# A change to a kernel

A Trainium2 kernel in Tile for eight cores. Each change is traced through the code before it is run; then its result is given, and at the end why.

## The inputs

From the reference program:

~~~python
kernel_name = 'mk_adaln_d1_jaxref_r8_21106e'
~~~

The reference program's inputs, by name, type and shape, before any split over the cores:

~~~text
L0_attn_x: bfloat16 [8, 256, 128]
L0_attn_Wq: bfloat16 [8, 128, 128]
L0_attn_bq: bfloat16 [8, 128]
L0_attn_Wk: bfloat16 [8, 128, 128]
L0_attn_bk: bfloat16 [8, 128]
L0_attn_Wv: bfloat16 [8, 128, 128]
L0_attn_bv: bfloat16 [8, 128]
L0_attn_Wo: bfloat16 [8, 128, 128]
L0_attn_bo: bfloat16 [8, 128]
L0_attn_ln1_s: bfloat16 [8, 128]
L0_attn_ln1_b: bfloat16 [8, 128]
L0_attn_Wf1: bfloat16 [8, 128, 512]
L0_attn_bf1: bfloat16 [8, 512]
L0_attn_Wf2: bfloat16 [8, 512, 128]
L0_attn_bf2: bfloat16 [8, 128]
L0_attn_ln2_s: bfloat16 [8, 128]
L0_attn_ln2_b: bfloat16 [8, 128]
L0_ffn_router_w: bfloat16 [128, 8]
L0_ffn_gate_w: bfloat16 [8, 128, 128]
L0_ffn_up_w: bfloat16 [8, 128, 128]
L0_ffn_down_w: bfloat16 [8, 128, 128]
L0_ffn_shared_gate_w: bfloat16 [128, 256]
L0_ffn_shared_up_w: bfloat16 [128, 256]
L0_ffn_shared_down_w: bfloat16 [256, 128]
L0_c: bfloat16 [8, 128]
L0_wmod: bfloat16 [128, 768]
~~~

## The kernel

This version passes the check below.

~~~python
from concourse import mybir
import concourse.bass as bass
A = mybir.AluOpType
F = mybir.ActivationFunctionType
F32 = mybir.dt.float32
BF = mybir.dt.bfloat16
FR = mybir.dt.float32r
F16 = mybir.dt.float16
NB = 8
def input_shard_spec():
    s = ("core_a", "core_b", "hbm")
    return {"L0_attn_x": (s, None, None), "L0_c": (s, None)}
def kernel(tc, ins, outs):
    nc = tc.nc
    out = outs[0]
    I = {k.replace("L0_attn_", "").replace("L0_ffn_", "").replace("L0_", ""): v for k, v in ins.items()}
    xin = ins["L0_attn_x"]
    V, S, P, T = nc.vector, nc.scalar, nc.gpsimd, nc.tensor
    E_ = mybir.EngineType
    order = tc.manual_schedule(engines={E_.PE, E_.Activation, E_.DVE, E_.Pool, E_.SP})
    with tc.sbuf_pool(name="w", bufs=1) as wp, tc.sbuf_pool(name="t", bufs=2) as tp, tc.psum_pool(name="ps", bufs=1) as pp:
        def sb(shape, dt, name):
            return wp.tile(shape, dt, name=name)
        order.__enter__()
        x_tm = sb([128, 2, 128], BF, "x_tm")
        nc.sync.dma_start(out=x_tm[:], in_=xin[0].rearrange("(p t) f -> p t f", t=2))
        ccol = sb([128, 1], BF, "ccol")
        nc.scalar.dma_start(out=ccol[:], in_=I["c"][:, :].rearrange("o f -> f o"))
        zz = sb([128, 512], BF, "zz")
        V.memset(zz[:], 0.0)
        lnt = sb([128, 128], BF, "lnt")
        V.memset(lnt[:], 0.0)
        lnq = sb([128, 128], BF, "lnq")
        V.memset(lnq[:], 0.0)
        wmod = sb([128, 768], BF, "wmod")
        nc.sync.dma_start(out=wmod[:], in_=I["wmod"][:, :])
        first = sb([128, 4, 128], BF, "first")
        for j, n in enumerate(("Wk", "Wq", "Wv", "Wo")):
            nc.sync.dma_start(out=first[:, j, :], in_=I[n][0])
        S.preload_act_table_set("exp_and_others")
        for j, n in enumerate(("bk", "bq", "bv")):
            nc.scalar.dma_start(out=lnq[32 * j:32 * j + 8, :], in_=I[n][:, :])
        ident = sb([128, 128], BF, "ident")
        P.memset(ident[:], 0.0)
        P.affine_select(out=ident[:], in_=ident[:], compare_op=A.not_equal, fill=1.0, base=0,
                        pattern=[[-1, 128]], channel_multiplier=1)
        BT = sb([128, 768], BF, "BT")
        V.memset(BT[:], 0.0)
        onm = sb([128, 128], BF, "onm")
        V.memset(onm[:], 1.0 / 128)
        onm32 = sb([128, 128], F32, "onm32")
        V.memset(onm32[:], 1.0 / 128)
        onmr = sb([128, 128], FR, "onmr")
        V.tensor_copy(onmr[:], onm[:])
        mhalf = sb([128, 1], F32, "mhalf")
        V.memset(mhalf[:], -0.5)
        epsz = sb([128, 1], F32, "epsz")
        V.memset(epsz[:], 1e-6)
        cen = sb([128, 128], BF, "cen")
        V.tensor_scalar(cen[:], ident[:], 1.0 / 128, None, A.subtract)
        id32 = sb([128, 128], F32, "id32")
        V.tensor_copy(id32[:], ident[:])
        cenr = sb([128, 128], FR, "cenr")
        V.tensor_copy(cenr[:], cen[:])
        cen32 = sb([128, 128], F32, "cen32")
        V.tensor_copy(cen32[:], cen[:])
        W = {}
        for n in ("Wk", "Wq", "Wv", "Wo"):
            W[n] = sb([128, NB, 128], F32, n)
        W["Wf1"] = sb([128, NB, 512], FR, "Wf1")
        W["Wf2"] = sb([128, NB, 4, 128], FR, "Wf2")
        first1 = sb([128, 512], BF, "first1")
        first2 = sb([128, 512], BF, "first2")
        nc.sync.dma_start(out=first1[:], in_=I["Wf1"][0])
        nc.sync.dma_start(out=first2[:].rearrange("p (j d) -> p j d", j=4), in_=I["Wf2"][0].rearrange("(p j) d -> p j d", j=4))
        boff = {"bf1": 256, "bo": 0, "bf2": 128}
        for n, o in boff.items():
            w = 512 if n == "bf1" else 128
            nc.sync.dma_start(out=BT[0:8, o:o + w], in_=I[n][:, :])
        Wb = sb([128, 3, NB, 128], BF, "Wb")
        for j, n in enumerate(("Wk", "Wq", "Wv")):
            nc.sync.dma_start(out=Wb[:, j], in_=I[n].rearrange("b d a -> d b a"))
        def load_block(n, lo, hi):
            if n == "Wf1":
                P.dma_start(out=W[n][:, lo:hi, :], in_=I[n][lo:hi].rearrange("b d a -> d b a"))
            elif n == "Wf2":
                P.dma_start(out=W[n][:, lo:hi], in_=I[n][lo:hi].rearrange("b (p j) d -> p b j d", j=4))
            else:
                P.dma_start(out=W[n][:, lo:hi, :], in_=I[n][lo:hi].rearrange("b d a -> d b a"))
        psK = pp.tile([128, 512], F32, name="psK")
        psQV = pp.tile([128, 512], F32, name="psQV")
        psF = [pp.tile([128, 512], F32, name=f"psF{h}") for h in range(2)]
        psO = [pp.tile([128, 512], F32, name=f"psO{h}") for h in range(2)]
        psL = [pp.tile([128, 512], F32, name=f"psL{h}") for h in range(2)]
        def hs(h):
            return slice(128 * h, 128 * h + 128)
        def bc(col, n):
            return col.to_broadcast([128, n])
        def mm(o, l, r, st, sp):
            T.matmul(o, l, r, start=st, stop=sp)
        def warm(bank, n):
            for _ in range(n):
                mm(bank[:], zz[:, 0:128], zz[:], True, True)
        warm(psK, 3)
        def set_eps(e):
            for h in range(2):
                V.memset(psL[h][:, 128:129], float((128 * e) ** 0.5))
        set_eps(1e-6)
        xT = sb([128, 256], BF, "xT")
        xT32 = sb([128, 256], F32, "xT32")
        st6 = sb([128, 2, 6], F32, "st6")
        mv = sb([128, 2, 2], F32, "mv")
        for h in range(2):
            mm(psO[h][:, 0:128], x_tm[:, h, :], ident[:], True, True)
        warm(psK, 2)
        for h in range(2):
            V.bn_stats(st6[:, h, :], x_tm[:, h, :])
        for h in range(2):
            V.bn_aggr(mv[:, h, :], st6[:, h, :])
        ve = sb([128, 2], F32, "ve")
        V.tensor_scalar(ve[:], mv[:, :, 1], 1e-5, None, A.add)
        r0 = sb([128, 2], F32, "r0")
        P.tensor_tensor(r0[:], ve[:], mhalf[:].to_broadcast([128, 2]), A.pow)
        for j, n in enumerate(("ln1_s", "ln1_b", "ln2_s", "ln2_b")):
            P.dma_start(out=lnt[8 * j:8 * j + 8, :], in_=I[n][:, :])
        for n in ("Wk", "Wq", "Wv", "Wo", "Wf1", "Wf2"):
            load_block(n, 1, 2)
        th = sb([128, 1], F32, "th")
        S.activation(th[:], ccol[:], F.Tanh, scale=0.5)
        for j, n in enumerate(("Wk", "Wq")):
            S.copy(W[n][:, 0, :], first[:, j, :])
        for h in range(2):
            V.tensor_copy(xT[:, hs(h)], psO[h][:, 0:128])
            mm(psF[h][:, 0:128], onm[:], xT[:, hs(h)], True, True)
        sc0 = sb([128, 1], F32, "sc0")
        V.scalar_tensor_tensor(sc0[:], th[:], 1.0, ccol[:], A.add, A.mult)
        scl = sb([128, 1], BF, "scl")
        V.tensor_scalar(scl[:], sc0[:], 0.5, None, A.mult)
        for j in range(6):
            mm(psQV[:, j:j + 1], wmod[:, 128 * j:128 * j + 128], scl[:], True, True)
        warm(psK, 1)
        for h in range(2):
            mm(psL[h][:, 384:512], bc(r0[:, h:h + 1], 128), id32[:], True, True)
        V.tensor_copy(xT32[:], xT[:])
        cs0 = sb([128, 256], F32, "cs0")
        for h in range(2):
            V.scalar_tensor_tensor(cs0[:, hs(h)], psF[h][:, 0:128], -1.0, xT32[:, hs(h)], A.mult, A.add)
        mod = sb([128, 6], F32, "mod")
        V.tensor_copy(mod[:], psQV[:, 0:6])
        onep = sb([128, 6], F32, "onep")
        V.tensor_scalar(onep[:], mod[:], 1.0, None, A.add)
        modb = sb([128, 6], BF, "modb")
        V.tensor_copy(modb[:], mod[:])
        bprev, bprevf = modb[:, 0:1], sb([128, 1], F32, "bprevf")
        V.tensor_copy(bprevf[:], bprev)
        bprevf = bprevf[:]
        xs = tp.tile([128, 256], F32, name="xs")
        for h in range(2):
            V.scalar_tensor_tensor(xs[:, hs(h)], cs0[:, hs(h)], onep[:, 1:2], psL[h][:, 384:512], A.mult, A.mult)
        S.preload_act_table_set("natural_log_exp_and_others")
        for n in range(3):
            mm(psO[1][:, 256 + n:257 + n], first[:, n, :], bprev, n == 0, n == 2)
        mm(psF[0][:, 256:384], lnq[:], ident[:, :], True, True)
        def project(i, x):
            for h in range(2):
                mm(psK[:, hs(h)], W["Wk"][:, i, :], x[:, hs(h)], True, True)
                mm(psQV[:, hs(h)], W["Wq"][:, i, :], x[:, hs(h)], True, True)
        project(0, xs)
        colq = sb([128, 3, 8], F32, "colq")
        V.tensor_copy(colq[:], psF[0][:, 256:352].rearrange("p (n i) -> p n i", n=3)[:, :, 0:8])
        colf = sb([128, 64], F32, "colf")
        bqa = sb([128, 3, 8], F32, "bqa")
        bq1a = sb([128, 3, 8], F32, "bq1a")
        nka = sb([128, 8], F32, "nka")
        def make_bias(src, sl):
            V.tensor_tensor(bqa[:, :, sl], src, colq[:, :, sl], A.add)
            V.tensor_scalar(nka[:, sl], bqa[:, 0, sl], -1.0, None, A.mult)
            V.tensor_scalar(bq1a[:, :, sl], bqa[:, :, sl], 1.0, None, A.add)
        def more_bias():
            make_bias(psO[1][:, 256:280].rearrange("p (n i) -> p n i", n=3)[:, :, 0:7], slice(1, 8))
        make_bias(psO[1][:, 256:259].unsqueeze(2), slice(0, 1))
        for j, n in ((2, "Wv"), (3, "Wo")):
            V.tensor_copy(W[n][:, 0, :], first[:, j, :])
        colb = sb([128, 64], BF, "colb")
        b1rs = sb([128, NB, 2], FR, "b1rs")
        def gates():
            mag = sb([128, 6], F32, "mag")
            V.scalar_tensor_tensor(mag[:], mod[:], -1.0, mod[:], A.mult, A.max)
            V.tensor_scalar(mag[:], mag[:], 0.25, None, A.max)
            sgn = sb([128, 6], F32, "sgn")
            V.tensor_scalar(sgn[:], mod[:], 0.0, 2.0, A.is_ge, A.mult)
            gate = sb([128, 6], F32, "gate")
            V.scalar_tensor_tensor(gate[:], sgn[:], -1.0, mag[:], A.add, A.mult)
            gab = sb([128, 6], BF, "gab")
            V.tensor_copy(gab[:], gate[:])
            sla = sb([128, 1], F32, "sla")
            V.tensor_tensor(sla[:], colf[:, 23:24], gate[:, 2:3], A.mult)
            bla = sb([128, 1], BF, "bla")
            V.tensor_tensor(bla[:], colf[:, 31:32], gate[:, 2:3], A.mult)
            blaf = sb([128, 1], F32, "blaf")
            V.tensor_copy(blaf[:], bla[:])
            return gab, sla, bla, blaf
        rw = sb([128, 8], BF, "rw")
        gw = sb([128, 10, 128], BF, "gw")
        uw = sb([128, 10, 128], BF, "uw")
        dw = sb([128, 10, 128], BF, "dw")
        dws = sb([128, 10, 128], BF, "dws")
        gbB = sb([128, 128], BF, "gbB")
        tri = sb([128, 8, 8], F32, "tri")
        late = []
        for n in ("Wk", "Wq", "Wv", "Wo", "Wf1", "Wf2"):
            late.append(lambda n=n: load_block(n, 2, 4))
        for n in ("Wk", "Wq", "Wv", "Wo", "Wf1", "Wf2"):
            late.append(lambda n=n: load_block(n, 4, 8))
        late.append(lambda: P.dma_start(out=rw[:], in_=I["router_w"][:, :]))
        late.append(lambda: P.dma_start(out=dw[:, 0:8, :], in_=I["down_w"].rearrange("e h f -> h e f")))
        late.append(lambda: P.dma_start(out=dw[:, 8:10, :], in_=I["shared_down_w"].rearrange("(e f) h -> f e h", e=2)))
        for t, n in ((gw, "gate"), (uw, "up")):
            late.append(lambda t=t, n=n: P.dma_start(out=t[:, 0:8, :], in_=I[n + "_w"].rearrange("e h f -> h e f")))
            late.append(lambda t=t, n=n: P.dma_start(out=t[:, 8:10, :], in_=I["shared_" + n + "_w"].rearrange("h (e f) -> h e f", e=2)))
        def load_more(k):
            for _ in range(k):
                if late:
                    late.pop(0)()
        tmv = [psL[h][:, 0:128] for h in range(2)]
        rbv = [psL[h][:, 384:512] for h in range(2)]
        mb1 = [psK[:, 256:384], psQV[:, 0:128]]
        mb2 = [psF[h][:, 0:128] for h in range(2)]
        fv = [psK[:, 0:128], psQV[:, 0:128]]
        pf = [[psF[0], psF[1]], [psO[0], psO[1]]]
        def ln_square(h):
            junk = tp.tile([128, 129], BF, name=f"junk{h}")
            var = tp.tile([128, 1], F32, name=f"var{h}")
            S.activation(junk[:], psL[h][:, 0:129], F.Square, scale=float(128 ** -0.5), accum_out=var[:])
            r = tp.tile([128, 1], F32, name=f"r{h}")
            P.tensor_tensor(r[:], var[:], mhalf[:], A.pow)
            return r
        def ln_center(h, x, bcol, g, mb):
            y = tp.tile([128, 128], F32, name=f"y{h}")
            V.scalar_tensor_tensor(y[:], x[:, hs(h)], bcol, g[:, hs(h)], A.add, A.add)
            cs = tp.tile([128, 128], F32, name=f"cs{h}")
            V.scalar_tensor_tensor(cs[:], mb[h], -1.0, y[:], A.mult, A.add)
            return cs
        def gelu_ln(src, x, bcol, mb, xr=None, brow=None):
            gr = tp.tile([128, 256], FR, name="gr")
            g = tp.tile([128, 256], F32, name="g")
            cs, r = [None, None], [None, None]
            for h in range(2):
                S.activation(gr[:, hs(h)], src[h], F.Gelu_apprx_tanh)
                if xr is not None:
                    mm(tmv[h], bc(brow, 128), cen[:], True, False)
                    mm(tmv[h], xr[:, hs(h)], cenr[:], False, False)
                mm(tmv[h], gr[:, hs(h)], cenr[:], False, True)
            S.activation(g[:, hs(0)], src[0], F.Gelu_apprx_tanh)
            r[0] = ln_square(0)
            S.activation(g[:, hs(1)], src[1], F.Gelu_apprx_tanh)
            r[1] = ln_square(1)
            for h in range(2):
                if xr is not None:
                    mm(mb[h], onm[:], bc(brow, 128), True, False)
                    mm(mb[h], onmr[:], xr[:, hs(h)], False, False)
                mm(mb[h], onmr[:], gr[:, hs(h)], False, True)
                cs[h] = ln_center(h, x, bcol, g, mb)
            return cs, r
        def spread(h, r):
            mm(rbv[h], bc(r[h][:], 128), id32[:], True, True)
        for i in range(NB):
            last = i == NB - 1
            sel = bc(ident[:, i:i + 1], 128)
            wk, wq, wv, wo = (W[n][:, i, :] for n in ("Wk", "Wq", "Wv", "Wo"))
            w1 = W["Wf1"][:, i, :].rearrange("d (f j) -> d j f", j=4)
            def ffn_bias(h):
                for j in range(4):
                    o = pf[h][j // 2][:, 128 * (j % 2):128 * (j % 2) + 128]
                    mm(o, BT[:, 256:768].rearrange("p (f j) -> p j f", j=4)[:, j, :], sel, j % 2 == 0, False)
                    mm(o.rearrange("p (a b) -> p a b", b=2), w1[:, j, :], b1rs[:, i, :].unsqueeze(1).to_broadcast([128, 64, 2]), False, False)
            mm(psO[0][:, 0:256], wv, xs[:], True, True)
            mk = tp.tile([128, 256], F32, name="mk")
            S.activation(mk[:], psK[:, 0:256], F.Relu, scale=-1.0, bias=nka[:, i:i + 1])
            ek = tp.tile([128, 256], F32, name="ek")
            S.activation(ek[:], mk[:], F.Exp, scale=-1.0)
            mq = tp.tile([128, 256], F32, name="mq")
            V.tensor_scalar(mq[:], psQV[:, 0:256], bqa[:, 1, i:i + 1], 0.0, A.add, A.min)
            eq = tp.tile([128, 256], F32, name="eq")
            S.activation(eq[:], mq[:], F.Exp)
            if i == 0:
                S.copy(W["Wf1"][:, 0, :], first1[:])
            xq = tp.tile([128, 256], F32, name="xq")
            V.tensor_scalar(xq[:], psQV[:, 0:256], bq1a[:, 1, i:i + 1], 1.0, A.add, A.max)
            K = tp.tile([128, 256], F32, name="K")
            ks = tp.tile([128, 1], F32, name="ks")
            V.scalar_tensor_tensor(K[:], psK[:, 0:256], bq1a[:, 0, i:i + 1], ek[:], A.add, A.max, accum_out=ks[:])
            Q = tp.tile([128, 256], F32, name="Q")
            V.scalar_tensor_tensor(Q[:], eq[:], -1.0, xq[:], A.add, A.add)
            lz = tp.tile([128, 256], F32, name="lz")
            S.activation(lz[:], Q[:], F.Ln, scale=ks[:], bias=epsz[:])
            z = tp.tile([128, 256], F32, name="z")
            S.activation(z[:], lz[:], F.Exp, scale=-1.0)
            S.preload_act_table(F.Gelu_apprx_tanh)
            kvj = tp.tile([128, 256], F32, name="kvj")
            kv0 = tp.tile([128, 1], F32, name="kv0")
            V.tensor_tensor_reduce(out=kvj[:], in0=K[:], in1=psO[0][:, 0:256], op0=A.mult, op1=A.add,
                                   scale=1.0, scalar=0.0, accum_out=kv0[:])
            kv = tp.tile([128, 1], F32, name="kv")
            V.scalar_tensor_tensor(kv[:], ks[:], bqa[:, 2, i:i + 1], kv0[:], A.mult, A.add)
            if i == 0:
                mm(psL[0][:, 256:320], lnt[:], ident[:, 0:64], True, True)
                V.tensor_copy(colf[:, 0:32], psL[0][:, 256:288])
                V.tensor_copy(b1rs[:], colf[:, 8:16].unsqueeze(2).to_broadcast([128, NB, 2]))
                V.tensor_copy(colb[:, 0:32], colf[:, 0:32])
            b1, b1f = colb[:, 8 + i:9 + i], colf[:, 8 + i:9 + i]
            warm(psO[1], 2)
            for h in range(2):
                mm(tmv[h], bc(bprev, 128), cen[:], True, False)
                mm(tmv[h], xs[:, hs(h)], cen32[:], False, False)
            ffn_bias(0)
            for h in range(2):
                mm(mb1[h], onm[:], bc(bprev, 128), True, False)
            for h in range(2):
                mm(psO[h][:, 0:128], BT[:, 0:128], sel, True, False)
            mm(mb1[0], onm32[:], xs[:, hs(0)], False, False)
            vv = tp.tile([128, 256], F32, name="vv")
            for h in range(2):
                V.scalar_tensor_tensor(vv[:, hs(h)], Q[:, hs(h)], kv[:], z[:, hs(h)], A.mult, A.mult)
                mm(psO[h][:, 0:128], wo, vv[:, hs(h)], False, True)
            mm(mb1[1], onm32[:], xs[:, hs(1)], False, False)
            if i == 0:
                V.tensor_copy(W["Wf2"][:, 0].rearrange("p j d -> p (j d)"), first2[:])
            cs, r = gelu_ln([psO[h][:, 0:128] for h in range(2)], xs, bprevf, mb1)
            ffn_bias(1)
            x1 = tp.tile([128, 256], F32, name="x1")
            x1r = tp.tile([128, 256], FR, name="x1r")
            for h in range(2):
                spread(h, r)
                V.scalar_tensor_tensor(x1r[:, hs(h)], cs[h][:], colf[:, i:i + 1], rbv[h], A.mult, A.mult)
            for h in range(2):
                V.scalar_tensor_tensor(x1[:, hs(h)], cs[h][:], colf[:, i:i + 1], rbv[h], A.mult, A.mult)
            load_more(3)
            for h in range(2):
                mm(fv[h], BT[:, 128:256], sel, True, False)
            hh = tp.tile([128, 2, 512], FR, name="hh")
            for h in range(2):
                for j in range(4):
                    mm(pf[h][j // 2][:, 128 * (j % 2):128 * (j % 2) + 128], w1[:, j, :], x1r[:, hs(h)], False, j % 2 == 1)
                for q in range(2):
                    S.activation(hh[:, h, 256 * q:256 * q + 256], pf[h][q][:, 0:256], F.Gelu_apprx_tanh)
            for h in range(2):
                for j in range(4):
                    mm(fv[h], W["Wf2"][:, i, j, :], hh[:, h, 128 * j:128 * j + 128], False, j == 3)
            if i == 0:
                gab, sla, bla, blaf = gates()
                P.memset(tri[:], 1.0)
                P.affine_select(out=tri[:], in_=tri[:], compare_op=A.is_gt, fill=0.0, base=0,
                                pattern=[[1, 8], [-1, 8]], channel_multiplier=0)
            if i == 1:
                mm(psO[1][:, 256:384], bc(gab[:, 5:6], 128), ident[:], True, True)
                V.tensor_copy(gbB[:], psO[1][:, 256:384])
            if last:
                for h in range(2):
                    V.memset(psO[h][:, 128:129], float((128 * 1e-5) ** 0.5))
                    mm(psO[h][:, 0:128], bc(bla[:], 128), cen[:], True, False)
                    mm(psO[h][:, 0:128], xT[:, hs(h)], cen[:], False, False)
            if 3 <= i:
                k2 = 2 * (i - 3)
                V.tensor_tensor(dws[:, k2:k2 + 2, :], dw[:, k2:k2 + 2, :], gbB[:].unsqueeze(1).to_broadcast([128, 2, 128]), A.mult)
            cs, r = gelu_ln(fv, x1, b1f, mb2, x1r, b1)
            if last:
                S.preload_act_table(F.Silu)
            else:
                S.preload_act_table_set("natural_log_exp_and_others")
            xn = tp.tile([128, 256], F32, name="xs")
            bprev, bprevf = colb[:, 24 + i:25 + i], colf[:, 24 + i:25 + i]
            for h in range(2):
                spread(h, r)
                V.scalar_tensor_tensor(xn[:, hs(h)], cs[h][:], sla[:] if last else colf[:, 16 + i:17 + i], rbv[h], A.mult, A.mult)
            if not last:
                if i == 0:
                    for k in range(7):
                        for n in range(3):
                            mm(psO[1][:, 256 + 8 * n + k:257 + 8 * n + k], Wb[:, n, k + 1, :], colb[:, 24 + k:25 + k], k + n == 0, k + n == 8)
                    more_bias()
                else:
                    warm(psO[1], 1)
                project(i + 1, xn)
                load_more(3)
            xs = xn
        h2p = tp.tile([128, 256], F32, name="h2p")
        h2 = sb([128, 256], F16, "h2")
        lgx = sb([128, 2, 16], F32, "lgx")
        V.memset(lgx[:], -3.0e38)
        top = sb([128, 2, 8], F32, "top")
        V.memset(top[:], -3.0e38)
        cs, r = [], []
        m3 = [psF[h][:, 128:256] for h in range(2)]
        for h in range(2):
            mm(m3[h], onm[:], bc(bla[:], 128), True, False)
            mm(m3[h], onm[:], xT[:, hs(h)], False, False)
        for h in range(2):
            mm(psO[h][:, 0:128], xs[:, hs(h)], cen32[:], False, True)
        for h in range(2):
            junk = tp.tile([128, 129], BF, name=f"junk{h}")
            var = tp.tile([128, 1], F32, name=f"var{h}")
            S.activation(junk[:], psO[h][:, 0:129], F.Square, scale=float(128 ** -0.5), accum_out=var[:])
            t = tp.tile([128, 1], F32, name=f"r{h}")
            P.tensor_tensor(t[:], var[:], mhalf[:], A.pow)
            r.append(t)
            mm(m3[h], onm32[:], xs[:, hs(h)], False, True)
        acc = [psL[h][:, 0:128] for h in range(2)]
        for h in range(2):
            mm(acc[h], xT[:, hs(h)], ident[:], True, False)
            mm(acc[h], bc(bla[:], 128), ident[:], False, False)
        for h in range(2):
            y = tp.tile([128, 128], F32, name=f"y{h}")
            V.scalar_tensor_tensor(y[:], xs[:, hs(h)], blaf[:], xT32[:, hs(h)], A.add, A.add)
            c3 = tp.tile([128, 128], F32, name=f"cs{h}")
            V.scalar_tensor_tensor(c3[:], m3[h], -1.0, y[:], A.mult, A.add)
            cs.append(c3)
        for h in range(2):
            rb3 = psO[h][:, 384:512]
            mm(rb3, bc(r[h][:], 128), id32[:], True, True)
            V.scalar_tensor_tensor(h2p[:, hs(h)], cs[h][:], onep[:, 4:5], rb3, A.mult, A.mult)
        for h in range(2):
            V.tensor_scalar(h2[:, hs(h)], h2p[:, hs(h)], mod[:, 3:4], None, A.add)
        banks = [psF[0], psF[1], psK, psQV]
        seq = [8, 9, 0, 1, 2, 3, 4, 5, 6, 7]
        pool_e = (0, 2)
        sus, pend = {}, {}
        def gate_up(n):
            e, b = seq[n], banks[n % 4]
            mm(b[:, 0:256], gw[:, e, :], h2[:], True, True)
            mm(b[:, 256:512], uw[:, e, :], h2[:], True, True)
            sg = tp.tile([128, 256], BF, name="sg", bufs=5)
            S.activation(sg[:], b[:, 0:256], F.Silu)
            pend[n] = (sg, b)
        def product(n):
            sg, b = pend[n]
            su = tp.tile([128, 256], BF, name="su", bufs=10)
            V.tensor_tensor(su[:], sg[:], b[:, 256:512], A.mult)
            sus[n] = su
        def down(n):
            for h in range(2):
                mm(acc[h], sus[n][:, hs(h)], dws[:, seq[n], :], False, n == 9)
        for h in range(2):
            mm(psO[0][:, 256 + 8 * h:264 + 8 * h], h2[:, hs(h)], rw[:], h == 0, h == 1)
        V.tensor_copy(lgx[:, :, 0:8], psO[0][:, 256:272].rearrange("p (a b) -> p a b", a=2))
        m8 = sb([128, 2, 8], F32, "m8")
        for h in range(2):
            V.max(m8[:, h, :], lgx[:, h, 0:8])
        dl = sb([128, 2, 8], F32, "dl")
        V.tensor_tensor(dl[:], lgx[:, :, 0:8], m8[:, :, 0:1].to_broadcast([128, 2, 8]), A.subtract)
        V.tensor_copy(top[:, :, 0:2], m8[:, :, 0:2])
        gate_up(0)
        th2 = sb([128, 2, 8], F32, "th2")
        S.activation(th2[:], dl[:], F.Tanh, scale=0.5)
        for n in range(1, 4):
            gate_up(n)
        for h in range(2):
            mm(acc[h], xs[:, hs(h)], id32[:], False, False)
        rep = sb([128, 2, 16], F32, "rep")
        for h in range(2):
            V.match_replace(rep[:, h, :], top[:, h, :], lgx[:, h, :], -3.2e38)
        om = sb([128, 2, 8], F32, "om")
        V.tensor_scalar(om[:], th2[:], -1.0, 1.0, A.mult, A.add)
        msk = sb([128, 2, 8], F32, "msk")
        V.tensor_tensor(msk[:], rep[:, :, 0:8], lgx[:, :, 0:8], A.not_equal)
        V.reciprocal(om[:], om[:])
        pe = sb([128, 2, 8], F32, "pe")
        V.scalar_tensor_tensor(pe[:], th2[:], 1.0, om[:], A.add, A.mult)
        sm = sb([128, 2], F32, "sm")
        V.tensor_reduce(sm[:], pe[:], mybir.AxisListType.X, A.add)
        V.tensor_tensor(msk[:], msk[:], pe[:], A.mult)
        ri = sb([128, 2], F32, "ri")
        V.reciprocal(ri[:], sm[:])
        product(0)
        comb = sb([128, 2, 8], BF, "comb")
        V.tensor_tensor(comb[:], msk[:], ri[:].unsqueeze(2).to_broadcast([128, 2, 8]), A.mult)
        combs = sb([128, 8, 256], BF, "combs")
        def comb_rows(k):
            for e in (2 * k, 2 * k + 1):
                for h in range(2):
                    o = 256 * (e % 2) + 128 * h
                    mm(psO[k % 2][:, o:o + 128], bc(comb[:, h, e:e + 1], 128), ident[:], o == 0, o == 384)
            if k < 3:
                S.copy(combs[:, 2 * k:2 * k + 2, :].rearrange("p a b -> p (a b)"), psO[k % 2][:])
        def scale(n):
            e = seq[n]
            sc = tp.tile([128, 256], BF, name="sc", bufs=8)
            (P if e in pool_e else V).tensor_tensor(sc[:], sus[n][:], combs[:, e, :] if e < 6 else psO[1][:, 256 * (e - 6):256 * (e - 6) + 256], A.mult)
            sus[n] = sc
        comb_rows(0)
        gate_up(4)
        product(1)
        gate_up(5)
        product(2)
        gate_up(6)
        comb_rows(1)
        product(3)
        gate_up(7)
        product(4)
        comb_rows(2)
        scale(2)
        scale(3)
        product(5)
        gate_up(8)
        product(6)
        scale(4)
        gate_up(9)
        scale(5)
        down(0)
        down(1)
        comb_rows(3)
        product(7)
        scale(6)
        down(3)
        down(2)
        product(8)
        product(9)
        scale(7)
        down(5)
        down(4)
        down(6)
        scale(8)
        down(7)
        scale(9)
        down(8)
        down(9)
        mine = sb([128, 2, 128], BF, "mine")
        S.copy(mine[:, 0, :], acc[0])
        V.tensor_copy(mine[:, 1, :], acc[1])
        order.__exit__(None, None, None)
        every = sb([128, 8, 256], BF, "every")
        rows = out[:, :, :].rearrange("r (p t) f -> p r (t f)", t=2)
        parts = [slice(32 * j, 32 * j + 32) for j in range(4)]
        with tc.collective(replica_groups=[list(range(8))], shared_outs=[every[:]], sems=4) as cc:
            for s_, recv in zip(parts, cc.sems):
                cc.remote_dma_broadcast_einops(every[s_], mine[s_].rearrange("p a b -> p (a b)"), remote_sem=recv, repeat="R p f -> S p R f")
            for j, (s_, recv) in enumerate(zip(parts, cc.sems)):
                cc.wait_inc(recv, 16, acquire=[every[s_]])
                (nc.sync, S)[j % 2].dma_start(out=rows[s_], in_=every[s_])
~~~

## The check

Each version is built for the chip and then run in the instruction-level simulator with its race detector on. The run must end, and the outputs must be finite and agree with the reference within bounds. A version can fail by a data race, a semaphore race, a deadlock, NaN or inf, wrong values, a read of memory that it has not written, or a refusal by the build. The simulator fills memory that was never written with NaN and refuses most reads of bytes that still belong to an earlier tile. Tile gives a tile its slot at its first write; tiles of one tag take their slots in the order in which the code first writes them, while other ready work may be reordered; a deadlock over slots is found when the kernel is built. The race detector takes semaphore waits and drains, with what follows from them, as order. Queue order serves between TensorE's matmuls and transposes, except in the row-tile case below; on another engine it does not order a compute instruction's write after an earlier compute instruction's read, whatever the distance. It also counts as data races, when nothing orders them, two engines on one PSUM bank and 32-partition quadrant, reads included; two matmuls from different row tiles of one tiling mode into one bank and quadrant; and two Pool instructions in which different Q7 cores both read or both write the same 16 partitions, the cores being counted from each operand's start partition. A wait on an engine's compute instruction covers its earlier compute instructions. Most reads of SBUF or PSUM bytes last written under another tensor's name are refused, padding included.

## Change 1, to the kernel above

~~~diff
--- before.py
+++ after.py
@@ -224,9 +224,10 @@
                     late.pop(0)()
         tmv = [psL[h][:, 0:128] for h in range(2)]
         rbv = [psL[h][:, 384:512] for h in range(2)]
-        mb1 = [psK[:, 256:384], psQV[:, 0:128]]
+        mb1 = [psK[:, 256:384], psQV[:, 256:384]]
         mb2 = [psF[h][:, 0:128] for h in range(2)]
         fv = [psK[:, 0:128], psQV[:, 0:128]]
+        psKQ = [psK, psQV]
         pf = [[psF[0], psF[1]], [psO[0], psO[1]]]
         def ln_square(h):
             junk = tp.tile([128, 129], BF, name=f"junk{h}")
@@ -274,24 +275,41 @@
                     o = pf[h][j // 2][:, 128 * (j % 2):128 * (j % 2) + 128]
                     mm(o, BT[:, 256:768].rearrange("p (f j) -> p j f", j=4)[:, j, :], sel, j % 2 == 0, False)
                     mm(o.rearrange("p (a b) -> p a b", b=2), w1[:, j, :], b1rs[:, i, :].unsqueeze(1).to_broadcast([128, 64, 2]), False, False)
-            mm(psO[0][:, 0:256], wv, xs[:], True, True)
+            if i == 0:
+                mm(psO[0][:, 0:256], wv, xs[:], True, True)
+            else:
+                for h in range(2):
+                    mm(psO[0][:, hs(h)], wv, xs[:, hs(h)], h == 0, h == 1)
             mk = tp.tile([128, 256], F32, name="mk")
-            S.activation(mk[:], psK[:, 0:256], F.Relu, scale=-1.0, bias=nka[:, i:i + 1])
             ek = tp.tile([128, 256], F32, name="ek")
-            S.activation(ek[:], mk[:], F.Exp, scale=-1.0)
             mq = tp.tile([128, 256], F32, name="mq")
-            V.tensor_scalar(mq[:], psQV[:, 0:256], bqa[:, 1, i:i + 1], 0.0, A.add, A.min)
             eq = tp.tile([128, 256], F32, name="eq")
-            S.activation(eq[:], mq[:], F.Exp)
-            if i == 0:
-                S.copy(W["Wf1"][:, 0, :], first1[:])
             xq = tp.tile([128, 256], F32, name="xq")
-            V.tensor_scalar(xq[:], psQV[:, 0:256], bq1a[:, 1, i:i + 1], 1.0, A.add, A.max)
             K = tp.tile([128, 256], F32, name="K")
             ks = tp.tile([128, 1], F32, name="ks")
-            V.scalar_tensor_tensor(K[:], psK[:, 0:256], bq1a[:, 0, i:i + 1], ek[:], A.add, A.max, accum_out=ks[:])
             Q = tp.tile([128, 256], F32, name="Q")
-            V.scalar_tensor_tensor(Q[:], eq[:], -1.0, xq[:], A.add, A.add)
+            def fmap_k(o, src):
+                V.scalar_tensor_tensor(K[:], src, bq1a[:, 0, i:i + 1], ek[:], A.add, A.max, accum_out=ks[:])
+            if i == 0:
+                S.activation(mk[:], psK[:, 0:256], F.Relu, scale=-1.0, bias=nka[:, i:i + 1])
+                S.activation(ek[:], mk[:], F.Exp, scale=-1.0)
+                V.tensor_scalar(mq[:], psQV[:, 0:256], bqa[:, 1, i:i + 1], 0.0, A.add, A.min)
+                S.activation(eq[:], mq[:], F.Exp)
+                S.copy(W["Wf1"][:, 0, :], first1[:])
+                V.tensor_scalar(xq[:], psQV[:, 0:256], bq1a[:, 1, i:i + 1], 1.0, A.add, A.max)
+                fmap_k(K, psK[:, 0:256])
+                V.scalar_tensor_tensor(Q[:], eq[:], -1.0, xq[:], A.add, A.add)
+            else:
+                for h in range(2):
+                    S.activation(mk[:, hs(h)], kq[:, 0, h, :], F.Relu, scale=-1.0, bias=nka[:, i:i + 1])
+                    V.tensor_scalar(mq[:, hs(h)], kq[:, 1, h, :], bqa[:, 1, i:i + 1], 0.0, A.add, A.min)
+                    S.activation(eq[:, hs(h)], mq[:, hs(h)], F.Exp)
+                    S.activation(ek[:, hs(h)], mk[:, hs(h)], F.Exp, scale=-1.0)
+                    V.tensor_scalar(xq[:, hs(h)], kq[:, 1, h, :], bq1a[:, 1, i:i + 1], 1.0, A.add, A.max)
+                    if h == 0:
+                        scale_x(1)
+                V.scalar_tensor_tensor(Q[:], eq[:], -1.0, xq[:], A.add, A.add)
+                fmap_k(K, kq[:, 0, :, :].rearrange("p a b -> p (a b)"))
             lz = tp.tile([128, 256], F32, name="lz")
             S.activation(lz[:], Q[:], F.Ln, scale=ks[:], bias=epsz[:])
             z = tp.tile([128, 256], F32, name="z")
@@ -335,6 +353,9 @@
                 V.scalar_tensor_tensor(x1r[:, hs(h)], cs[h][:], colf[:, i:i + 1], rbv[h], A.mult, A.mult)
             for h in range(2):
                 V.scalar_tensor_tensor(x1[:, hs(h)], cs[h][:], colf[:, i:i + 1], rbv[h], A.mult, A.mult)
+            if not last:
+                for n in ("Wk", "Wq"):
+                    P.tensor_scalar(W[n][:, i + 1, :], W[n][:, i + 1, :], colf[:, 16 + i:17 + i], None, A.mult)
             load_more(3)
             for h in range(2):
                 mm(fv[h], BT[:, 128:256], sel, True, False)
@@ -370,19 +391,33 @@
                 S.preload_act_table_set("natural_log_exp_and_others")
             xn = tp.tile([128, 256], F32, name="xs")
             bprev, bprevf = colb[:, 24 + i:25 + i], colf[:, 24 + i:25 + i]
+            if last:
+                for h in range(2):
+                    spread(h, r)
+                    V.scalar_tensor_tensor(xn[:, hs(h)], cs[h][:], sla[:], rbv[h], A.mult, A.mult)
+                xs = xn
+                break
+            if i == 0:
+                for k in range(7):
+                    for n in range(3):
+                        mm(psO[1][:, 256 + 8 * n + k:257 + 8 * n + k], Wb[:, n, k + 1, :], colb[:, 24 + k:25 + k], k + n == 0, k + n == 8)
+                more_bias()
+            kq = tp.tile([128, 2, 2, 128], F32, name="kq")
+            rbs = tp.tile([128, 256], F32, name="rbs")
+            def scale_x(h, i=i, xn=xn, cs=cs, kq=kq, rbs=rbs):
+                if h == 1:
+                    V.scalar_tensor_tensor(xn[:, hs(h)], cs[h][:], colf[:, 16 + i:17 + i], rbs[:, hs(h)], A.mult, A.mult)
+                V.tensor_tensor(kq[:, :, h, :], psKQ[h][:, 0:256].rearrange("p (n t) -> p n t", n=2),
+                                rbs[:, hs(h)].unsqueeze(1).to_broadcast([128, 2, 128]), A.mult)
             for h in range(2):
                 spread(h, r)
-                V.scalar_tensor_tensor(xn[:, hs(h)], cs[h][:], sla[:] if last else colf[:, 16 + i:17 + i], rbv[h], A.mult, A.mult)
-            if not last:
-                if i == 0:
-                    for k in range(7):
-                        for n in range(3):
-                            mm(psO[1][:, 256 + 8 * n + k:257 + 8 * n + k], Wb[:, n, k + 1, :], colb[:, 24 + k:25 + k], k + n == 0, k + n == 8)
-                    more_bias()
-                else:
-                    warm(psO[1], 1)
-                project(i + 1, xn)
-                load_more(3)
+                (V.tensor_copy, S.copy)[h](rbs[:, hs(h)], rbv[h])
+                if h == 0:
+                    V.scalar_tensor_tensor(xn[:, hs(h)], cs[h][:], colf[:, 16 + i:17 + i], rbs[:, hs(h)], A.mult, A.mult)
+                mm(psKQ[h][:, 0:128], W["Wk"][:, i + 1, :], cs[h][:], True, True)
+                mm(psKQ[h][:, 128:256], W["Wq"][:, i + 1, :], cs[h][:], True, True)
+            scale_x(0)
+            load_more(3)
             xs = xn
         h2p = tp.tile([128, 256], F32, name="h2p")
         h2 = sb([128, 256], F16, "h2")
~~~

### Trace

1. The hunks, in order:
- Aliases: `mb1[1]` moves from `psQV[:, 0:128]` to `psQV[:, 256:384]`; `psKQ = [psK, psQV]` is new.
- Loop head: for i >= 1 the `wv` matmul into `psO[0]` is split by halves of `xs`, with start on h=0 and stop on h=1.
- Feature map: i = 0 keeps the old operations. For i >= 1 the sources are `kq[:, 0, h, :]` and `kq[:, 1, h, :]`, and `scale_x(1)` is called inside the h = 0 pass. K and Q change order.
- After `x1`: Pool scales `W["Wk"][:, i + 1, :]` and `W["Wq"][:, i + 1, :]` in place by `colf[:, 16 + i:17 + i]`.
- Loop tail: the last trip breaks out. The others add tags "kq" (128x2x2x128 F32, 2 KiB per partition) and "rbs" (1 KiB), two buffers each. They project `cs[h]` into `psKQ[h]`, and `scale_x` is defined for deferred use. `project(i + 1, xn)` and `warm(psO[1], 1)` go.

2. Does the moved `mb1[1]` meet another accumulation group in bank psQV? At i = 0 columns 0:256 hold the Q projection, a finished group. `mm(mb1[h], onm[:], bc(bprev, 128), True, False)` clears bits of the bank but not its data. The group runs through `mm(mb1[1], onm32[:], xs[:, hs(1)], False, False)` to the stop matmul in `gelu_ln`. The next start in that bank is `mm(fv[h], BT[:, 128:256], sel, True, False)`, coded after `gelu_ln` returned. No second start falls between. The move is also needed: for i >= 1 columns 0:256 hold K and Q of half 1, and 256:384 stays clear of them.

3. The split `wv` matmuls at i >= 1: is the second half's result sound with start False? h = 0 with start clears the bits of bank psO[0] and sets them on columns 0:128. h = 1 on columns 128:256 finds bits clear and overwrites, the behaviour that the Trainium skill gives on its PSUM page for a matmul without `first_mm`. Flags are fine. Its operand `xs[:, hs(1)]` needs its writer found.

4. Who writes `xs[:, hs(1)]` before trip i = 1? At the end of trip 0, `xn = tp.tile([128, 256], F32, name="xs")` is a new tile. The loop runs:
- h = 0: `spread`, copy into `rbs`, then under `if h == 0:` the write of `xn[:, hs(0)]`, then two matmuls.
- h = 1: `spread`, `S.copy` into `rbs`, no write of `xn`, then two matmuls on `cs[1]`.
Then comes `scale_x(0)`. In it, the write of `xn[:, hs(h)]` stands under `if h == 1:`, so this call writes only `kq[:, :, 0, :]`. `load_more(3)` and `xs = xn` follow. At that point columns 128:256 of the new tile have no writer.

5. Trip i = 1 begins. The `wv` else branch runs first: h = 0 reads columns 0:128, written; h = 1 reads columns 128:256. The only writer of those columns is `scale_x(1)`, called further down inside the feature-map loop under `if h == 0:`. So in code order the read comes before the write.

6. Could the tracked dependencies or a reorder repair this? Dependencies follow the order in which instructions are traced: a read traced first and a write traced second give a write-after-read edge, so the write waits for the matmul. `order = tc.manual_schedule(...)` also names PE and DVE. The closure does not write at definition time; `def scale_x(h, i=i, xn=xn, ...)` merely binds names. Nothing puts the write first.

7. What bytes lie there? Tag "xs" has two buffers. The first tile, before the loop, takes one slot and is written in both halves. Trip 0's `xn` is the second tile and takes the other slot, so its columns 128:256 have not been written under that tag. The matmul contracts over 128 partitions of such memory. On trips 2 and later the slot would hold bytes of the tile two trips back, again another tile's data. The read is therefore bad on every schedule.

8. The remaining places. Pool's scaling: for i = 0 block 1 came from `load_block(n, 1, 2)`; for i = 1 block 2 comes from the first six late loads, three at each `load_more(3)` of trip 0. For i = 3, blocks 4:8 of Wk and Wq are late items 6 and 7, popped in trip 1. Operands are SBUF F32 with a [128, 1] scalar; each Q7 core stays on its own 16 partitions. The scaling by row matches `xn`'s factor `colf[:, 16 + i]`, and `rbs` restores the per-token factor, so the algebra of `kq` holds.

9. New operand rules: `kq` is a VectorE product with one PSUM input (`psKQ[h]`) and one SBUF input, legal. `S.copy` from PSUM to SBUF is legal. The cs-times-W matmuls are both F32. `kq` is read at h = 1 after `scale_x(1)` writes `kq[:, :, 1, :]`, since that call ends the h = 0 pass. `fmap_k` reads `kq[:, 0]` after both halves.

10. Tags: `cs1` has two buffers and one new tile per `gelu_ln`. Trip i's second `cs1` is last read in `scale_x(1)` of trip i+1, before that trip's first `gelu_ln` allocates, so no slot cycle appears. On the last trip both `xn` halves are written before the `break`.

11. Weighing: the one fault found is the `wv` matmul of trip 1 on `xs[:, hs(1)]`, before `scale_x(1)` has written it. It is certain and comes early, before any wrong value could reach an output. It should show as a read of memory never written; a NaN carried from that read is the nearest alternative label.

Verdict before the run: it reads memory that it has not written, or goes out of bounds (chance of passing: 3 in 100).

### Result

The version read memory that it had not written, or went out of bounds.

~~~text
concourse.bass_interp.WorkerFailure: Worker process crashed during simulation: 1 (exit code 1), 2 (exit code 1), 3 (exit code 1), 4 (exit code 1), 5 (exit code 1), 6 (exit code 1), 7 (exit code 1), 8 (exit code 1)
Worker 1 raised RuntimeError: Attempt to read data for sbuf tensor xs_455 (id: 110) accessed memory that's uninitialized
(The other workers' errors are in this exception's `raised`, and on stderr.)
~~~

## Trying a fix

Steps 4, 5 and 7 found this fault: the uninitialized `xs_455` of the message is likely trip 0's `xn`, read by the split `wv` matmul. A repair that keeps the deferral must put the h = 1 matmul after `scale_x(1)`; the feature-map passes do so.

~~~diff
--- before.py
+++ after.py
@@ -278,7 +278,4 @@
             if i == 0:
                 mm(psO[0][:, 0:256], wv, xs[:], True, True)
-            else:
-                for h in range(2):
-                    mm(psO[0][:, hs(h)], wv, xs[:, hs(h)], h == 0, h == 1)
             mk = tp.tile([128, 256], F32, name="mk")
             ek = tp.tile([128, 256], F32, name="ek")
@@ -302,4 +299,5 @@
             else:
                 for h in range(2):
+                    mm(psO[0][:, hs(h)], wv, xs[:, hs(h)], h == 0, h == 1)
                     S.activation(mk[:, hs(h)], kq[:, 0, h, :], F.Relu, scale=-1.0, bias=nka[:, i:i + 1])
                     V.tensor_scalar(mq[:, hs(h)], kq[:, 1, h, :], bqa[:, 1, i:i + 1], 0.0, A.add, A.min)
~~~

Pass h = 0 reads the half written in the tail and ends with `scale_x(1)`; pass h = 1 then reads a written half. No other TensorE instruction comes between the two matmuls, so the flags of `psO[0]` hold, and both precede the read into `kvj`. No tile or space is added. What remains is a fault the early stop hid, in the in-place weight scaling, the `kq` path or the rounding; the traced algebra and bank use show none. Chance of passing: 88 in 100.

The patched version passed the check.

The run confirms that the `wv` order was the only fault the check reports; the patched version was not run on a chip. The patch cures: h = 1 now reads a half that `scale_x(1)` has written, and the wait this brings is the one the data need. The h = 0 matmul keeps its place in TensorE's order, so no part of the change is given up. The weight scaling and the `kq` path passed only together.

## Why change 1 failed

For most reads, every part of a tile that an instruction reads must be written before it in code order: a write traced later can only be ordered after the read. The rule against reading unwritten memory comes from the check, and the order from the code.

A chip would be harmed as well (not run): trip 1 would multiply `wv` with whatever bytes the slot held. The kernel before the change wrote both halves of `xn` in its tail loop.

The trace in hindsight. Steps 4 and 5 decided it, and hold.

Step 2 is false in "The move is also needed": for i >= 1 `scale_x(1)` has read columns 0:256 of `psQV` into `kq` before the first matmul into `mb1[1]` in code order, so the old place would not have lost K and Q. Its finding that no second start falls inside the moved group stands.

The patched version's pass bears out the findings of steps 8 and 9, and that of step 2 on the moved group, for the simulator only.

To carry over. When the write of a tile or of a part of it is moved later, as here into a closure called in the next trip, list every read of that part and check that each stands after the write in code order.
